# A change to a kernel

A Trainium2 kernel in raw Bass. Each change is traced through the code before it is run; then its result is given, and at the end why.

## The inputs

From the reference program:

~~~python
kernel_name = 'mk_flamingo_gated_d1_seqx_r4_1c551d'
~~~

The reference program's inputs, by name, type and shape:

~~~text
x: float32 [32, 128, 256]
ctx_768: float32 [32, 128, 192]
g_xattn: float32 [1]
g_ffn: float32 [1]
L0_xattn_Wq: float32 [256, 1024]
L0_xattn_Wk: float32 [192, 1024]
L0_xattn_Wv: float32 [192, 1024]
L0_xattn_Wo: float32 [1024, 256]
L0_xattn_bo: float32 [256]
L0_ffn_gate_w: float32 [8, 256]
L0_ffn_fc1_w: float32 [8, 1024, 256]
L0_ffn_fc1_b: float32 [8, 1, 1024]
L0_ffn_fc2_w: float32 [8, 1024, 256]
L0_ffn_fc2_b: float32 [8, 1, 256]
~~~

## The kernel

This version passes the check below. Parts that the changes do not touch are left out, as marked.

~~~python
import concourse.bass as bass
from concourse import mybir
from contextlib import ExitStack
P = 128
B, S, D, DE = 32, 128, 256, 192
HEADS, DH = 16, 64
INNER = HEADS * DH
E, H = 8, 1024
N = B * S
CAP = 2 * ((N + E - 1) // E)
EPS = 1e-5
SCALE = 1.0 / 8.0
GB = 4
NG = B // GB
TOK = GB * S
NP = HEADS // 2
DK = D // P
HALF = INNER // 2
R2 = DE - P
HK = H // P
EH = CAP // P
W = D + 2
BIG = 65536.0
V_AHEAD = 2
ROUND_UP = (20480 - 18656) // 4
LINE_UP = 64 // 4
def pass_gate(eng, sem):
    eng.sem_inc(sem, 1)
class Steps:
    def __init__(self, eng, sem):
        self.eng, self.sem, self.base, self.n = eng, sem, 0, 0
    def mark(self, ins):
        ins.then_inc(self.sem, 1)
        self.n += 1
        return self.n
    def after(self, n=None):
        self.eng.wait_ge(self.sem, self.base + (self.n if n is None else n))
    def enter(self, base):
        self.base, self.n = base, 0
STEPS = NG * NP
MISC = {2: ["O0", "O1"], 4: ["XA", "XB"], 5: ["LG"], 6: ["PR"]}
def misc_of(u):
    g, j = divmod(u, NP)
    if j == NP - 1:
        return ["FA", "FB"] if g < NG - 1 else []
    return MISC.get(j, []) if g > 0 else []
def gated_block(nc, x, ctxT, g_x, g_f, wq, wk, wv, wo, bo, gateT, fc1T, fc1b, fc2, fc2b, out):
    f32 = mybir.dt.float32
    disp = nc.dram_tensor("disp", [E * CAP, W], f32, kind="Internal").ap()
    x_v = x.rearrange("b p d -> p b d")
    out_v = out.rearrange("b p d -> p b d")
    out_rows = out.rearrange("b p d -> (b p) d")
    with ExitStack() as keep:
        def sem(name):
            return keep.enter_context(nc.semaphore(name))
        fixed = keep.enter_context(nc.sbuf_tensor("fixed", [P, W + 2], f32))
        blank, tanh_g = fixed[:, 0:W], fixed[:, W:W + 2]
        running = keep.enter_context(nc.sbuf_tensor("running", [P, 2, GB + 1, E], f32))
        ident = keep.enter_context(nc.sbuf_tensor("ident", [P, P], f32))
        first = keep.enter_context(nc.sbuf_tensor("first", [P, E, EH], f32))
        keep.enter_context(nc.sbuf_tensor("round_up", [P, ROUND_UP], f32))
        w1_raw = keep.enter_context(nc.sbuf_tensor("w1_raw", [P, DK, H], f32))
        w2_raw = keep.enter_context(nc.sbuf_tensor("w2_raw", [P, HK, D], f32))
        w1_split = [keep.enter_context(nc.sbuf_tensor(f"w1_split{n}", [P, DK, H], mybir.dt.float32r)) for n in range(2)]
        w2_split = [keep.enter_context(nc.sbuf_tensor(f"w2_split{n}", [P, HK, D], mybir.dt.float32r)) for n in range(2)]
        s_e0_lo = sem("e0_lo")
        shared = (s_e0_lo, first, blank, running, tanh_g, ident, w1_raw, w2_raw, w1_split, w2_split)
        block = keep.enter_context(nc.Block())
        with ExitStack() as ctx:
            attention(nc, ctx, block, sem, x_v, out_v, disp, ctxT, g_x, g_f, wq, wk, wv, wo, bo, gateT, fc1T, fc2, shared)
        with ExitStack() as ctx:
            experts(nc, ctx, block, sem, out_rows, disp, fc1T, fc1b, fc2, fc2b, shared)
def keep_warm(nc, bank, lhsT, rhs, count):
    for _ in range(count):
        nc.tensor.matmul(bank[:, 0:rhs.shape[-1]], lhsT, rhs, start=True, stop=True)
def load_expert(sp, fc1T, fc2, e, w1_raw, w2_raw, done_sem):
    sp.dma_start(w1_raw[:, :, :], fc1T[bass.ds(e, 1), :, :].rearrange("o (k p) h -> p (o k) h", p=P)).then_inc(done_sem, 16)
    sp.dma_start(w2_raw[:, :, :], fc2[bass.ds(e, 1), :, :].rearrange("o (k p) d -> p (o k) d", p=P)).then_inc(done_sem, 16)
def attention(nc, ctx, block, sem, x_v, out_v, disp, ctxT, g_x, g_f, wq, wk, wv, wo, bo, gateT, fc1T, fc2, shared):
    f32, f32r, i32, u32 = mybir.dt.float32, mybir.dt.float32r, mybir.dt.int32, mybir.dt.uint32
    ALU, ACT, AX = mybir.AluOpType, mybir.ActivationFunctionType, mybir.AxisListType.X
    def sb(name, shape, dt=f32):
        return ctx.enter_context(nc.sbuf_tensor(name, shape, dt))
    s_e0_lo, first, blank, running, tanh_g, ident, w1_raw, w2_raw, w1_split, w2_split = shared
    (wq_h, wq_l), (wo_h, wo_l) = w1_split, w2_split
    wk_h, wk_l, wk_d = (sb(n, [P, INNER], f32r) for n in ("wk_h", "wk_l", "wk_d"))
    wk_e = sb("wk_e", [P, INNER], f32r)
    wv_h, wv_l, wv_d = (sb(n, [P, INNER], f32r) for n in ("wv_h", "wv_l", "wv_d"))
    wv_e = sb("wv_e", [P, INNER], f32r)
    v_sb = sb("v_sb", [P, 2, GB, HALF])
    xT_h, xT_l = sb("xT_h", [P, DK, TOK], f32r), sb("xT_l", [P, DK, TOK], f32r)
    c_h, c_l, c_d, c_t = ([sb(f"{n}{par}", [P, TOK], f32r) for par in range(2)] for n in ("c_h", "c_l", "c_d", "c_t"))
    c_raw = sb("c_raw", [P, 2, TOK])
    work = sb("work", [P, 2 * 1024])
    probs = [work[:, 0:1024].rearrange("p (s k) -> p s k", s=8), sb("probs_odd", [P, 2 * GB, P])]
    xn2T = work[:, 1024:2048].rearrange("p (k t) -> p k t", k=DK)
    rows = sb("rows", [P, 3, GB, D])
    xn, xr, x1 = (rows[:, n] for n in range(3))
    flat_rows = rows.rearrange("p a b d -> p a (b d)")
    q_sb, k_sb = sb("q_sb", [P, TOK]), [sb(f"k_sb{par}", [P, TOK]) for par in range(2)]
    pT = sb("pT", [P, 2, TOK])
    sb("line_up", [P, LINE_UP])
    aT_h, aT_l = sb("aT_h", [P, NP, TOK], f32r), sb("aT_l", [P, NP, TOK], f32r)
    packed = sb("packed", [P, GB, W])
    xn2 = packed[:, :, 0:D]
    flat_packed = packed.rearrange("p b w -> p (b w)")
    wv_raw, wk_raw = [work[:, 0:INNER], flat_rows[:, 1]], [flat_rows[:, 2], flat_packed[:, 0:INNER]]
    tri, ones, iota = (sb(n, [P, P]) for n in ("tri", "ones", "iota"))
    bias_o = sb("bias_o", [P, D])
    gate_sb = sb("gate_sb", [P, DK, E])
    stats1, mv1, rstd1 = sb("stats1", [P, GB, 6]), sb("mv1", [P, GB, 2]), sb("rstd1", [P, GB])
    stats2, mv2, rstd2 = sb("stats2", [P, GB, 6]), sb("mv2", [P, GB, 2]), sb("rstd2", [P, GB])
    var1, var2, mhalf = sb("var1", [P, GB]), sb("var2", [P, GB]), sb("mhalf", [P, GB])
    negmax = sb("negmax", [P, 2, 8])
    sums = sb("sums", [P, 2, 8])
    rsum = sb("rsum", [P, 8])
    logits, top, topi = sb("logits", [P, GB, E]), sb("top", [P, GB, E]), sb("topi", [P, GB, E], u32)
    choice = sb("choice", [P, 2, GB])
    mask = sb("mask", [P, 2, GB, E])
    gdiff = sb("gdiff", [P, GB])
    place, loc, late, slot = sb("place", [P, 3, GB, E]), sb("loc", [P, 3, GB]), sb("late", [P, 2, GB]), sb("slot", [P, 2, GB])
    ranks = sb("ranks", [P, 2 * 2 * GB * E])
    slots = sb("slots", [P, 2, GB], u32)
    token = sb("token", [P, GB])
    rank = sb("rank", [P, E, EH])
    lower_half = sb("lower_half", [P, 1])
    def ps(name):
        return ctx.enter_context(nc.psum_tensor(name, [P, TOK], f32))
    key_bank, value_bank, query_bank, out_bank = ps("key_bank"), ps("value_bank"), ps("query_bank"), ps("out_bank")
    score = [ps("score0"), ps("score1")]
    probT = [ps("probT0"), ps("probT1")]
    (
        s_consts, s_wo_in, s_c_in, s_x_in, s_xr_in, s_small_in, s_w_hi,
        s_w_lo, s_tanh, s_bias_o, s_blank, s_q_ready, s_k_ready, s_v_ready, s_s_ready, s_pt_ready,
        s_av_ready, s_o_ready, s_xt_ready, s_lg_ready, s_pr_ready, s_packed, s_f_ready, s_at_hi,
        s_f_hi, s_q_done, s_k_done, s_v_done, s_pt_done0, s_pt_done1, s_at_split, s_f_split, s_negmax,
        s_exp, s_p_ready, s_o_done, s_xa_done, s_xb_done, s_lg_done, s_pr_done, s_first_done, s_stats1,
        s_rstd1, s_xn_ready, s_stats2, s_rstd2, s_xn2_ready, s_mask_ready, s_gdiff, s_gexp,
        s_slot_ready, s_blank_out, s_disp, s_disp_done, s_c_ready, s_xr_ready, s_x1_out, s_w_rest,
        s_dve_self, s_pool_self, s_dve_gate, s_pool_gate, s_e0_in, s_c0_hi, s_e0_hi,
    ) = (sem("a_" + name) for name in (
        "consts", "wo_in", "c_in", "x_in", "xr_in", "small_in", "w_hi",
        "w_lo", "tanh", "bias_o", "blank", "q_ready", "k_ready", "v_ready", "s_ready", "pt_ready",
        "av_ready", "o_ready", "xt_ready", "lg_ready", "pr_ready", "packed", "f_ready", "at_hi",
        "f_hi", "q_done", "k_done", "v_done", "pt_done0", "pt_done1", "at_split", "f_split", "negmax",
        "exp", "p_ready", "o_done", "xa_done", "xb_done", "lg_done", "pr_done", "first_done", "stats1",
        "rstd1", "xn_ready", "stats2", "rstd2", "xn2_ready", "mask_ready", "gdiff", "gexp",
        "slot_ready", "blank_out", "disp", "disp_done", "c_ready", "xr_ready", "x1_out", "w_rest",
        "dve_self", "pool_self", "dve_gate", "pool_gate", "e0_in", "c0_hi", "e0_hi",
    ))
    s_wv_in, s_wq_in, s_wk_in = ([sem(f"a_{n}_in{half}") for half in range(2)] for n in ("wv", "wq", "wk"))
    def misc_done(kind, g):
        return {
            "O0": (s_o_done, 2 * g - 1), "O1": (s_o_done, 2 * g), "XA": (s_xa_done, g), "XB": (s_xb_done, g),
            "LG": (s_lg_done, g), "PR": (s_pr_done, g),
            "FA": (s_f_split, 2 * g + 3), "FB": (s_f_split, 2 * g + 4),
        }[kind]
    def query_bank_free(u):
        kinds = misc_of(u - 1) if u else []
        return misc_done(kinds[0], (u - 1) // NP) if kinds else (s_q_done, u)
    def attended_bank(w):
        return key_bank if w == STEPS - 1 else out_bank
    @block.sync
    def _(sp):
        def load_x(g, dst, done_sem):
            sp.dma_start(rows[:, dst], x_v[:, bass.ds(g * GB, GB), :]).then_inc(done_sem, 16)
        def load_ctx(g):
            cols = bass.ds(g * TOK, TOK)
            sp.dma_start(c_raw[:, 0, :], ctxT[0:P, cols]).then_inc(s_c_in, 16)
            sp.dma_start(c_raw[0:R2, 1, :], ctxT[P:DE, cols]).then_inc(s_c_in, 16)
            sp.dma_start(c_raw[R2:P, 1, :], ctxT[P:DE, cols]).then_inc(s_c_in, 16)
        load_x(0, 0, s_x_in)
        load_ctx(0)
        def load_kv(w, dst, half, done_sem):
            cols = slice(half * HALF, (half + 1) * HALF)
            sp.dma_start(dst[:, 0:HALF], w[0:P, cols]).then_inc(done_sem, 16)
            sp.dma_start(dst[0:R2, HALF:INNER], w[P:DE, cols]).then_inc(done_sem, 16)
            sp.dma_start(dst[R2:P, HALF:INNER], w[P:DE, cols]).then_inc(done_sem, 16)
        for half in range(2):
            cols = slice(half * HALF, (half + 1) * HALF)
            load_kv(wv, wv_raw[half], half, s_wv_in[half])
            sp.dma_start(w1_raw[:, :, cols], wq[:, cols].rearrange("(k p) n -> p k n", p=P)).then_inc(s_wq_in[half], 16)
            load_kv(wk, wk_raw[half], half, s_wk_in[half])
        for k, (src, n) in enumerate(((g_x, 0), (g_f, 1))):
            sp.dma_start(tanh_g[:, n:n + 1], src.rearrange("(o n) -> o n", o=1).to_broadcast([P, 1])).then_inc(s_small_in, 16)
        sp.dma_start(bias_o[:, :], bo.rearrange("(o n) -> o n", o=1).to_broadcast([P, D])).then_inc(s_small_in, 16)
        sp.dma_start(gate_sb[:, :, :], gateT.rearrange("(k p) e -> p k e", p=P)).then_inc(s_small_in, 16)
        sp.dma_start(w2_raw[:, :, :], wo.rearrange("(j p) n -> p j n", p=P)).then_inc(s_wo_in, 16)
        def iteration(g, nxt, has_prev):
            if nxt is not None:
                sp.wait_ge(s_f_ready, 2 * g + 2)
                load_x(nxt, 0, s_x_in)
            if g < NG - 2:
                sp.wait_ge(s_c_ready, g + 2)
                load_ctx(g + 2)
            if has_prev:
                if not isinstance(g, int) or g > 1:
                    sp.wait_ge(s_o_done, 2 * g - 2)
                load_x(g - 1, 1, s_xr_in)
                store(g - 1, g)
        def store(g, whole):
            sp.wait_ge(s_stats2, whole)
            sp.dma_start(out_v[:, bass.ds(g * GB, GB), :], x1).then_inc(s_x1_out, 16)
        sp.wait_ge(s_c_ready, 1)
        load_ctx(1)
        iteration(0, 1, False)
        sp.wait_ge(s_blank, 1)
        sp.dma_start(disp.rearrange("(t p) w -> p t w", p=P),
                     blank[:, :].unsqueeze(1).to_broadcast([P, E * CAP // P, W])).then_inc(s_blank_out, 16)
        sp.wait_ge(s_w_lo, 2)
        sp.wait_ge(s_w_rest, 4)
        load_expert(sp, fc1T, fc2, 0, w1_raw, w2_raw, s_e0_in)
        iteration(1, 2, True)
        for g in range(2, NG - 1):
            iteration(g, g + 1, True)
        iteration(NG - 1, None, True)
        sp.wait_ge(s_o_done, 2 * NG - 2)
        load_x(NG - 1, 1, s_xr_in)
        store(NG - 1, NG + 1)
        sp.wait_ge(s_x1_out, 16 * NG)
        sp.wait_ge(s_disp_done, NG + 1)
        sp.wait_ge(s_x_in, 16 * NG)
        sp.wait_ge(s_c_in, 48 * NG)
    @block.gpsimd
    def _(pool):
        me = Steps(pool, s_pool_self)
        me.mark(nc.gpsimd.memset(ident[:, :], 0.0))
        me.mark(nc.gpsimd.memset(tri[:, :], 1.0))
        nc.gpsimd.memset(ones[:, :], 1.0)
        nc.gpsimd.memset(lower_half[:, :], 0.0)
        nc.gpsimd.memset(mhalf[:, :], -0.5)
        me.mark(nc.gpsimd.memset(running[:, :, :, :], 0.0))
        me.after()
        nc.gpsimd.affine_select(out=ident[:, :], in_=ident[:, :], compare_op=ALU.not_equal, fill=1.0, base=0,
                                pattern=[[-1, P]], channel_multiplier=1)
        nc.gpsimd.affine_select(out=tri[:, :], in_=tri[:, :], compare_op=ALU.is_gt, fill=0.0, base=0,
                                pattern=[[1, P]], channel_multiplier=-1)
        nc.gpsimd.affine_select(out=lower_half[:, :], in_=lower_half[:, :], compare_op=ALU.is_ge, fill=1.0, base=R2 - 1,
                                pattern=[[0, 1]], channel_multiplier=-1)
        nc.gpsimd.iota(iota[:, :], pattern=[[1, P]], base=0, channel_multiplier=0, allow_small_or_imprecise_dtypes=True)
        nc.gpsimd.iota(rank[:, :, :], pattern=[[0, E], [P, EH]], base=0, channel_multiplier=1,
                       allow_small_or_imprecise_dtypes=True)
        nc.gpsimd.memset(blank[:, 0:D], 0.0)
        nc.gpsimd.memset(blank[:, D:D + 1], float(N))
        nc.gpsimd.memset(blank[:, D + 1:W], 0.0).then_inc(s_blank, 1)
        me.mark(nc.gpsimd.iota(token[:, :], pattern=[[P, GB]], base=-TOK, channel_multiplier=1,
                               allow_small_or_imprecise_dtypes=True))
        me.after()
        pool.sem_inc(s_consts, 1)
        def copy(out_, in_):
            return nc.gpsimd.tensor_scalar(out_, in_, 1.0, 0.0, ALU.mult, ALU.add)
        def rstd(var_mv, var, r, ready, value, out_sem, b=slice(0, GB)):
            pool.wait_ge(ready, value)
            pass_gate(pool, s_pool_gate)
            me.mark(nc.gpsimd.tensor_scalar(var[:, b], var_mv[:, b, 1], EPS, None, ALU.add))
            me.after()
            nc.gpsimd.tensor_tensor(r[:, b], var[:, b], mhalf[:, b], ALU.pow).then_inc(out_sem, 1)
        def split_ctx(n):
            h, l, d, t = (tiles[n % 2] for tiles in (c_h, c_l, c_d, c_t))
            pool.wait_ge(s_c_in, 48 * (n + 1))
            pass_gate(pool, s_pool_gate)
            if n == 0:
                pool.wait_ge(s_c0_hi, 1)
            else:
                copy(h[:, :], c_raw[:, 0, :])
                me.mark(copy(t[:, :], c_raw[:, 1, :]))
                me.after()
            nc.gpsimd.tensor_tensor(l[:, :], c_raw[:, 0, :], h[:, :].bitcast(f32), ALU.subtract)
            me.mark(nc.gpsimd.tensor_scalar(t[:, :], t[:, :].bitcast(f32), lower_half[:, 0:1], 0.0, ALU.mult, ALU.add))
            me.after()
            nc.gpsimd.tensor_tensor(d[:, :], c_raw[:, 1, :], t[:, :].bitcast(f32), ALU.subtract).then_inc(s_c_ready, 1)
        rstd(mv1, var1, rstd1, s_stats1, 1, s_rstd1)
        split_ctx(0)
        def split(pieces):
            for h, l, full, r in pieces:
                me.mark(copy(h, full))
            me.after()
            for h, l, full, r in pieces[:-1]:
                me.mark(nc.gpsimd.tensor_tensor(l[r], full[r], h[r].bitcast(f32), ALU.subtract))
            me.after()
            h, l, full, r = pieces[-1]
            me.mark(nc.gpsimd.tensor_tensor(l[r], full[r], h[r].bitcast(f32), ALU.subtract))
            me.after()
            pool.sem_inc(s_w_rest, 1)
        cols, whole = slice(HALF, INNER), slice(0, P)
        pool.wait_ge(s_wv_in[1], 48)
        split([(wv_h[:, cols], wv_l[:, cols], wv_raw[1][:, 0:HALF], whole), (wv_d[:, cols], wv_e[:, cols], wv_raw[1][:, HALF:INNER], slice(R2, P))])
        pool.wait_ge(s_wq_in[1], 16)
        split([(wq_h[:, k, cols], wq_l[:, k, cols], w1_raw[:, k, cols], whole) for k in range(DK)])
        pool.wait_ge(s_wk_in[1], 48)
        split([(wk_h[:, cols], wk_l[:, cols], wk_raw[1][:, 0:HALF], whole), (wk_d[:, cols], wk_e[:, cols], wk_raw[1][:, HALF:INNER], slice(0, R2))])
        pool.wait_ge(s_wo_in, 16)
        split([(wo_h[:, j, :], wo_l[:, j, :], w2_raw[:, j, :], whole) for j in range(NP)])
        def add_bias(g):
            pool.wait_ge(s_xr_in, 16 * g)
            pool.wait_ge(s_bias_o, 1)
            for b in range(GB):
                last = nc.gpsimd.tensor_tensor(xr[:, b, :], xr[:, b, :], bias_o[:, :], ALU.add)
            last.then_inc(s_xr_ready, 1)
        def dispatch(g):
            pool.wait_ge(s_disp_done, g)
            pass_gate(pool, s_pool_gate)
            me.mark(nc.gpsimd.tensor_scalar(token[:, :], token[:, :], float(TOK), None, ALU.add))
            me.after()
            pass_gate(pool, s_pool_gate)
            copy(packed[:, :, D], token[:, :]).then_inc(s_packed, 1)
            pool.wait_ge(s_gexp, g)
            pool.wait_ge(s_slot_ready, g)
            pool.wait_ge(s_packed, g)
            pass_gate(pool, s_pool_gate)
            for j in range(2):
                for b in range(GB):
                    pool.indirect_dma_start(
                        out=disp[:, :], out_offset=bass.IndirectOffsetOnAxis(ap=slots[:, j, b:b + 1], axis=0),
                        in_=packed[:, b, :], in_offset=None,
                        bounds_check=E * CAP - 1, oob_is_err=False).then_inc(s_disp, 16)
        def dispatched(g):
            if isinstance(g, int) and g == 0:
                pool.wait_ge(s_blank_out, 16)
            else:
                pool.wait_ge(s_disp, 16 * 2 * GB * g)
            pool.sem_inc(s_disp_done, 1)
        def iteration(g, has_prev, has_next):
            if has_prev:
                add_bias(g)
            if has_next:
                rstd(mv1, var1, rstd1, s_stats1, g + 2, s_rstd1)
            if has_prev:
                rstd(mv2, var2, rstd2, s_stats2, g, s_rstd2)
            else:
                split_ctx(1)
            if g < NG - 2:
                pool.wait_ge(s_k_ready, NP * (g + 1))
                split_ctx(g + 2)
            if has_prev:
                dispatch(g)
            dispatched(g)
        def finish():
            add_bias(NG)
            for half in range(2):
                rstd(mv2, var2, rstd2, s_stats2, NG + half, s_rstd2, slice(2 * half, 2 * half + 2))
            dispatch(NG)
            dispatched(NG)
        pool.wait_ge(s_consts, 1)
        for g in range(NG):
            iteration(g, g > 0, g < NG - 1)
        finish()
    @block.tensor
    def _(pe):
        mm = nc.tensor.matmul
        pe.wait_ge(s_consts, 1)
        def query(u):
            c = slice((u % NP) * P, (u % NP + 1) * P)
            pe.wait_ge(*query_bank_free(u))
            if u % NP == 0:
                pe.wait_ge(s_f_split, 2 * (u // NP) + 2)
            if u == 0:
                pe.wait_ge(s_w_lo, 2)
            if u == NP // 2:
                pe.wait_ge(s_w_rest, 2)
            for k in range(DK):
                mm(query_bank[:, :], wq_h[:, k, c], xT_h[:, k, :], start=(k == 0), stop=False)
                mm(query_bank[:, :], wq_h[:, k, c], xT_l[:, k, :], start=False, stop=False)
                last = mm(query_bank[:, :], wq_l[:, k, c], xT_h[:, k, :], start=False, stop=(k == DK - 1))
            last.then_inc(s_q_ready, 1)
        def keys_main(i):
            g, j = divmod(i, NP)
            c = slice(j * P, (j + 1) * P)
            if i == 0:
                pe.wait_ge(s_v_done, V_AHEAD)
                pe.wait_ge(s_w_lo, 3)
            else:
                pe.wait_ge(s_k_done, i)
            if i == NP // 2:
                pe.wait_ge(s_w_rest, 3)
            if j == 0:
                pe.wait_ge(s_c_ready, g + 1)
            mm(key_bank[:, :], wk_h[:, c], c_h[g % 2][:, :], start=True, stop=False)
            mm(key_bank[:, :], wk_h[:, c], c_l[g % 2][:, :], start=False, stop=False)
            mm(key_bank[:, :], wk_l[:, c], c_h[g % 2][:, :], start=False, stop=False)
            mm(key_bank[:, :], wk_d[:, c], c_d[g % 2][:, :], start=False, stop=False)
        def keys_rest(i):
            g, j = divmod(i, NP)
            c = slice(j * P, (j + 1) * P)
            mm(key_bank[:, :], wk_e[0:R2, c], c_d[g % 2][0:R2, :], start=False, stop=True).then_inc(s_k_ready, 1)
        def values_main(bank, i):
            g, n = divmod(i, NP)
            b, half = n % GB, n // GB
            cols, keys = slice(half * HALF, (half + 1) * HALF), slice(b * P, (b + 1) * P)
            if n == 0:
                pe.wait_ge(s_c_ready, g + 1)
            if i == GB:
                pe.wait_ge(s_w_rest, 1)
            mm(bank[:, :], c_h[g % 2][:, keys], wv_h[:, cols], start=True, stop=False)
            mm(bank[:, :], c_h[g % 2][:, keys], wv_l[:, cols], start=False, stop=False)
            mm(bank[:, :], c_l[g % 2][:, keys], wv_h[:, cols], start=False, stop=False)
            mm(bank[:, :], c_d[g % 2][:, keys], wv_d[:, cols], start=False, stop=False)
        def values_rest(bank, i):
            g, n = divmod(i, NP)
            b, half = n % GB, n // GB
            cols, keys = slice(half * HALF, (half + 1) * HALF), slice(b * P, (b + 1) * P)
            mm(bank[:, :], c_t[g % 2][R2:P, keys], wv_e[R2:P, cols], start=False, stop=True).then_inc(s_v_ready, 1)
        def front(bank, k):
            for b in range(GB):
                last = nc.tensor.transpose(bank[:, b * P:(b + 1) * P], xn[:, b, k * P:(k + 1) * P], ident[:, :])
            last.then_inc(s_f_ready, 1)
        def transpose_probs(w):
            for hh in range(2):
                pe.wait_ge(s_p_ready, 2 * w + hh + 1)
                pe.wait_ge((s_pt_done0, s_pt_done1)[hh], w)
                for b in range(GB):
                    last = nc.tensor.transpose(probT[hh][:, b * P:(b + 1) * P], probs[w % 2][:, hh * GB + b, :], ident[:, :])
                last.then_inc(s_pt_ready, 1)
        def weigh_values(w):
            g, j = divmod(w, NP)
            bank = attended_bank(w)
            pe.wait_ge(s_v_done, NP * g + GB * (j // GB + 1))
            pe.wait_ge(s_pt_done0, w + 1)
            pe.wait_ge(s_pt_done1, w + 1)
            for b in range(GB):
                for hh in range(2):
                    cols = slice((j % 4) * P + hh * DH, (j % 4) * P + (hh + 1) * DH)
                    last = mm(bank[hh * DH:(hh + 1) * DH, b * P:(b + 1) * P], v_sb[:, j // 4, b, cols],
                              pT[:, hh, b * P:(b + 1) * P], start=True, stop=True)
            last.then_inc(s_av_ready, 1)
        def scores(u):
            pe.wait_ge(s_q_done, u + 1)
            pe.wait_ge(s_k_done, u + 1)
            pe.wait_ge(s_exp, 2 * u)
            for b in range(GB):
                for hh in range(2):
                    r, t = slice(hh * DH, (hh + 1) * DH), slice(b * P, (b + 1) * P)
                    last = mm(score[hh][:, t], q_sb[r, t], k_sb[u % 2][r, t], start=True, stop=True)
                    if b == GB - 1:
                        last.then_inc(s_s_ready, 1)
        def project_out(bank, g, b0):
            pe.wait_ge(s_w_rest, 4)
            pe.wait_ge(s_at_split, 8 * g - 1)
            for i in range(2):
                o, t = bank[:, i * D:(i + 1) * D], slice((b0 + i) * P, (b0 + i + 1) * P)
                for j in range(NP):
                    if i == 0 and j == NP - 1:
                        pe.wait_ge(s_at_split, 8 * g)
                    mm(o, aT_h[:, j, t], wo_h[:, j, :], start=(j == 0), stop=False)
                    mm(o, aT_h[:, j, t], wo_l[:, j, :], start=False, stop=False)
                    last = mm(o, aT_l[:, j, t], wo_h[:, j, :], start=False, stop=(j == NP - 1))
            last.then_inc(s_o_ready, 1)
        def misc(kind, bank, g):
            if kind in ("O0", "O1"):
                project_out(bank, g, 0 if kind == "O0" else 2)
            elif kind in ("XA", "XB"):
                pe.wait_ge(s_xn2_ready, g)
                k = 0 if kind == "XA" else 1
                for b in range(GB):
                    last = nc.tensor.transpose(bank[:, b * P:(b + 1) * P], xn2[:, b, k * P:(k + 1) * P], ident[:, :])
                last.then_inc(s_xt_ready, 1)
            elif kind == "LG":
                pe.wait_ge(s_xa_done, g)
                pe.wait_ge(s_xb_done, g)
                for b in range(GB):
                    for k in range(DK):
                        last = mm(bank[:, b * E:(b + 1) * E], xn2T[:, k, b * P:(b + 1) * P], gate_sb[:, k, :],
                                  start=(k == 0), stop=(k == DK - 1))
                last.then_inc(s_lg_ready, 1)
            elif kind == "PR":
                pe.wait_ge(s_mask_ready, g)
                flat = mask[:, :, :, :].rearrange("p j b e -> p (j b e)")
                mm(bank[:, 0:64], tri[:, :], flat, start=True, stop=True)
                mm(bank[:, 64:128], ones[:, :], flat, start=True, stop=True).then_inc(s_pr_ready, 1)
            else:
                if kind == "FA":
                    pe.wait_ge(s_xn_ready, g + 2)
                front(bank, 0 if kind == "FA" else 1)
        keep_warm(nc, key_bank, ident[:, :], ident[:, :], 16)
        pe.wait_ge(s_xn_ready, 1)
        front(query_bank, 0)
        front(out_bank, 1)
        pe.wait_ge(s_w_lo, 1)
        for i, bank in ((0, value_bank), (1, key_bank)):
            values_main(bank, i)
            values_rest(bank, i)
        def step(u):
            kinds, w, i = misc_of(u), u - 2, u + V_AHEAD
            if w >= 0:
                transpose_probs(w)
            query(u)
            if u == 0:
                keys_main(0)
                keys_rest(0)
                pe.wait_ge(s_v_done, 1)
                values_main(value_bank, i)
                keys_main(1)
# ... lines 493 to 515 left out
        def wait_warm(count):
            keep_warm(nc, key_bank, wk_h[:, 0:P], wk_h[:, 0:TOK], count)
# ... lines 518 to 546 left out
    def _(act):
        def high(out_, in_, scale=1.0):
            return nc.scalar.activation(out_, in_, ACT.Copy, scale=scale)
# ... lines 550 to 565 left out
        def attention_high(w):
            act.wait_ge(s_av_ready, w + 1)
            high(aT_h[:, w % NP, :], attended_bank(w)[:, :]).then_inc(s_at_hi, 1)
        def exponentials(w, hh):
            act.wait_ge(s_negmax, 2 * w + 1 + hh)
            for b in range(GB):
                c = hh * GB + b
                last = nc.scalar.activation(probs[w % 2][:, c, :], score[hh][:, b * P:(b + 1) * P], ACT.Exp,
                                            bias=negmax[:, w % 2, c:c + 1], accum_out=sums[:, w % 2, c:c + 1])
            last.then_inc(s_exp, 1)
        def keys_out(i):
            act.wait_ge(s_k_ready, i + 1)
            high(k_sb[i % 2][:, :], key_bank[:, :]).then_inc(s_k_done, 1)
        def values_out(i):
            g, n = divmod(i, NP)
            act.wait_ge(s_v_ready, i + 1)
            if g > 0 and n % GB == 0:
                act.wait_ge(s_av_ready, NP * (g - 1) + GB * (n // GB + 1))
            high(v_sb[:, n // GB, n % GB, :], value_bank[:, :]).then_inc(s_v_done, 1)
        def step(u):
# ... lines 586 to 597 left out
            if "PR" in kinds:
                act.wait_ge(s_gdiff, g)
                nc.scalar.activation(packed[:, :, D + 1], gdiff[:, :], ACT.Exp).then_inc(s_gexp, 1)
            if "FA" in kinds:
                for k in range(DK):
# ... lines 603 to 610 left out
        def finish():
# ... lines 612 to 622 left out
            act.wait_ge(s_gdiff, NG)
            nc.scalar.activation(packed[:, :, D + 1], gdiff[:, :], ACT.Exp).then_inc(s_gexp, 1)
            act.wait_ge(s_o_ready, 2 * NG)
            high(wo_h[:, :, :], w2_raw[:, :, :]).then_inc(s_e0_hi, 1)
# ... lines 627 to 630 left out
    def _(dve):
        me = Steps(dve, s_dve_self)
        V = nc.vector
        def low(out_, full, high_):
            return V.tensor_tensor(out_, full, high_.bitcast(f32), ALU.subtract)
        def row_stats(src, st, batches):
            for b in batches:
                last = me.mark(V.bn_stats(st[:, b, :], src[:, b, :]))
            return last
        def stats(src, st, mv, out_sem):
            whole_stats(row_stats(src, st, range(GB)), st, mv, out_sem)
        def whole_stats(n, st, mv, out_sem, batches=range(GB)):
            me.after(n)
            pass_gate(dve, s_dve_gate)
            for b in batches:
                last = V.bn_aggr(mv[:, b, :], st[:, b, :])
            last.then_inc(out_sem, 1)
        def normalise(dst, src, mv, r, out_sem, batches=range(GB)):
            for b in batches:
                last = V.tensor_scalar(dst[:, b, :], src[:, b, :], mv[:, b, 0:1], r[:, b:b + 1], ALU.subtract, ALU.mult)
            last.then_inc(out_sem, 1)
# ... lines 652 to 655 left out
        def low_kv(raw, l, h, d, e, r):
            low(l[:, 0:HALF], raw[:, 0:HALF], h[:, 0:HALF])
            low(e[r, 0:HALF], raw[r, HALF:INNER], d[r, 0:HALF]).then_inc(s_w_lo, 1)
        def first_values(b, bank):
            dve.wait_ge(s_v_ready, b + 1)
            V.tensor_copy(v_sb[:, 0, b, :], bank[:, :]).then_inc(s_v_done, 1)
# ... lines 662 to 690 left out
        def route_counts(g):
            n = me.mark(V.tensor_copy(running[:, :, 0, :], running[:, :, GB, :]))
            me.after(n)
            dve.wait_ge(s_pr_done, g)
            pr = ranks[:, :].rearrange("p (w j b e) -> p w j b e", w=2, j=2, b=GB)
            for b in range(GB):
                n = me.mark(V.tensor_tensor(running[:, :, b + 1, :], pr[:, 1, :, b, :], running[:, :, b, :], ALU.add))
                me.after(n)
# ... lines 699 to 718 left out
        def attention_low(w):
            dve.wait_ge(s_at_hi, w + 1)
            low(aT_l[:, w % NP, :], attended_bank(w)[:, :], aT_h[:, w % NP, :]).then_inc(s_at_split, 1)
        def maxima(w):
            for hh in range(2):
                dve.wait_ge(s_s_ready, 2 * w + 1 + hh)
                V.tensor_reduce(negmax[:, w % 2, hh * GB:(hh + 1) * GB],
                                score[hh][:, :].rearrange("p (i k) -> p i k", i=GB), axis=AX, op=ALU.max,
                                negate=True).then_inc(s_negmax, 1)
        def probs_out(w):
            for hh, pt_done in enumerate((s_pt_done0, s_pt_done1)):
                dve.wait_ge(s_pt_ready, 2 * w + 1 + hh)
                V.tensor_copy(pT[:, hh, :], probT[hh][:, :]).then_inc(pt_done, 1)
        def scale_probs(w, hh):
            c = slice(hh * GB, (hh + 1) * GB)
            dve.wait_ge(s_exp, 2 * w + 1 + hh)
            n = me.mark(V.reciprocal(rsum[:, c], sums[:, w % 2, c]))
            me.after(n)
            V.tensor_tensor(probs[w % 2][:, c, :], probs[w % 2][:, c, :],
                            rsum[:, c].unsqueeze(2).to_broadcast([P, GB, P]), ALU.mult).then_inc(s_p_ready, 1)
        def residual_start(g):
            dve.wait_ge(s_xr_ready, g)
            if not isinstance(g, int) or g > 1:
                dve.wait_ge(s_x1_out, 16 * g - 16)
        def residual(g, bank, n):
            dve.wait_ge(s_o_ready, 2 * g - 1 + n)
            V.scalar_tensor_tensor(out=x1[:, 2 * n:2 * n + 2, :], in0=bank[:, :].rearrange("p (b d) -> p b d", b=2),
                                   scalar=tanh_g[:, 0:1], in1=xr[:, 2 * n:2 * n + 2, :], op0=ALU.mult,
                                   op1=ALU.add).then_inc(s_o_done, 1)
            dve.wait_ge(s_o_done, 2 * g - 1 + n)
            return row_stats(x1, stats2, (2 * n, 2 * n + 1))
# ... lines 750 to 836 left out
def experts(nc, ctx, block, sem, out_rows, disp, fc1T, fc1b, fc2, fc2b, shared):
    f32, f32r, i32, u32 = mybir.dt.float32, mybir.dt.float32r, mybir.dt.int32, mybir.dt.uint32
    ALU, ACT, AX = mybir.AluOpType, mybir.ActivationFunctionType, mybir.AxisListType.X
    def sb(name, shape, dt=f32):
        return ctx.enter_context(nc.sbuf_tensor(name, shape, dt))
# ... lines 842 to 856 left out
    def ps(name):
        return ctx.enter_context(nc.psum_tensor(name, [P, TOK], f32))
# ... lines 859 to 874 left out
    EB = 2
    TURNS = E // EB
    @block.sync
    def _(sp):
        def load_bias(e, par):
            sp.dma_start(b1[par][:, :], fc1b[bass.ds(e, 1), :, :].rearrange("o p m -> p (o m)")).then_inc(biases[par], 16)
            sp.dma_start(b2[par][:, :], fc2b[bass.ds(e, 1), 0, :].to_broadcast([P, D])).then_inc(biases[par], 16)
# ... lines 882 to 894 left out
        def load_rows(e, half):
            src = disp_v[bass.ds(e, 1), half * TOK:(half + 1) * TOK, :]
            sp.dma_start(rows[half][:, :, :], src.rearrange("o (i p) w -> p (o i) w", p=P)).then_inc(rows_in[half], 16)
# ... lines 898 to 910 left out
        for half in range(2):
            sp.wait_ge(rows_in[half], 16 * (E + 1))
            sp.wait_ge(scatters[half], 16 * GB * E)
    @block.gpsimd
    def _(pool):
        def scatter(n, e, par, half):
# ... lines 917 to 928 left out
        def split_low(e, par):
            pool.wait_ge(s_w_hi, 2 * e - 1)
            for k in range(DK):
                nc.gpsimd.tensor_tensor(w1_l[par][:, k, :], w1_raw[:, k, :], w1_h[par][:, k, :].bitcast(f32), ALU.subtract)
            pool.wait_ge(s_w_hi, 2 * e)
            nc.gpsimd.tensor_tensor(w2_l[par][:, :, :], w2_raw[:, :, :], w2_h[par][:, :, :].bitcast(f32),
                                    ALU.subtract).then_inc(s_w_lo, 1)
        def step(e, par):
            split_low(e + 1, 1 - par)
            for half in range(2):
                scatter(2 * e + half, e, par, half)
# ... lines 940 to 949 left out
        def transpose_rows(loads, half):
            pe.wait_ge(rows_in[half], loads)
            for k in range(DK):
                for b in range(GB):
                    last = nc.tensor.transpose(rT[k][:, b * P:(b + 1) * P], rows[half][:, b, k * P:(k + 1) * P], ident[:, :])
                last.then_inc(s_rt_ready, 1)
# ... lines 956 to 984 left out
        def wait_warm(count):
            keep_warm(nc, down[0], w1_h[0][:, 0, 0:P], w1_h[0][:, 0, 0:TOK], count)
# ... lines 987 to 995 left out
        def split_high(e, par):
            act.wait_ge(s_w_in, 32 * e)
            nc.scalar.activation(w1_h[par][:, :, :], w1_raw[:, :, :], ACT.Copy).then_inc(s_w_hi, 1)
            nc.scalar.activation(w2_h[par][:, :, :], w2_raw[:, :, :], ACT.Copy).then_inc(s_w_hi, 1)
        def high_rows(n):
            for k in range(DK):
                act.wait_ge(s_rt_ready, 2 * n + k + 1)
                nc.scalar.activation(rT_h[:, k, :], rT[k][:, :], ACT.Copy).then_inc(s_rt_hi, 1)
# ... lines 1004 to 1027 left out
    def _(dve):
        me = Steps(dve, s_dve_self)
        V = nc.vector
# ... lines 1031 to 1046 left out
        def low_rows(n):
            for k in range(DK):
                dve.wait_ge(s_rt_hi, 2 * n + k + 1)
                V.tensor_tensor(rT_l[:, k, :], rT[k][:, :], rT_h[:, k, :].bitcast(f32), ALU.subtract).then_inc(s_rt_split, 1)
# ... lines 1051 to 1074 left out
def kernel(**inputs):
# ... lines 1076 to 1095 left out
    args = [nc.dram_tensor(k, v.shape, _mybir.dt.from_np(v.dtype), kind="ExternalInput").ap() for k, v in arrays.items()]
    out = nc.dram_tensor("out_dram", (B, S, D), _mybir.dt.float32, kind="ExternalOutput").ap()
# ... lines 1098 to 1101 left out
~~~

## The check

Each version is built for the chip and then run in the instruction-level simulator with its race detector on. The run must end, and the outputs must be finite and agree with the reference within bounds. A version can fail by a data race, a semaphore race, a deadlock, NaN or inf, wrong values, a read of memory that it has not written, or a refusal by the build. The simulator fills memory that was never written with NaN and refuses most reads of bytes that still belong to an earlier tile.

## Change 1, to the kernel above

~~~diff
--- before.py
+++ after.py
@@ -19,7 +19,7 @@
 R2 = DE - P
 HK = H // P
 EH = CAP // P
-W = D + 2
+W = D + 32
 BIG = 65536.0
 V_AHEAD = 2
 ROUND_UP = (20480 - 18656) // 4
~~~

### Trace

1. The single hunk alters `W = D + 2` (258) to `W = D + 32` (288). It touches `disp` `[E * CAP, W]`, `fixed` `[P, W + 2]` with its views `blank` and `tanh_g`, `packed` `[P, GB, W]` with its views `xn2` and `flat_packed`, the blank DMA, the indirect scatter, and the row loads in `experts`. No semaphore, PSUM bank or loop bound changes.

2. `fixed` is now 290 columns: `blank` is 0:288 and `tanh_g` is 288:290. `tanh_g[:, n:n + 1]` still lands at 288 and 289, disjoint from `blank`. Does the blanking cover the wider row? The memsets are `blank[:, 0:D]`, `blank[:, D:D + 1]` and `blank[:, D + 1:W]`, now 0:256, 256 and 257:288. All 288 columns are written before `s_blank` reaches 1, and the sync queue waits for it. The Pool cores each memset their own partitions, and the wait follows the increment of the last memset. This one closes.

3. `disp.rearrange("(t p) w -> p t w", p=P)` has 8192 rows, so t = 64, which equals `E * CAP // P`. The source is `[P, 64, 288]` and the shapes agree.

4. SBUF space in attention, in bytes. CAP is 1024 and EH is 8. Taking the kernel's own `ROUND_UP` figure, `w1_raw` began at 20480. Raw and split weights take 49152, giving 69632. The k and v weights take 32768 (102400), `v_sb` 16384 (118784), `xT` 8192 (126976), `c_*` 16384 (143360), `c_raw` 4096 (147456), `work` 8192 (155648), `probs_odd` 4096 (159744), `rows` 12288 (172032), q and k 6144 (178176), `pT` 4096 (182272), `line_up` 64 (182336), and `aT` 32768 (215104). `packed` was 4128 (219232).

5. The small tensors after it: tri/ones/iota 1536, bias 1024, gate 64, stats groups 288, var/mhalf 48, negmax/sums/rsum 160, logits/top/topi 384, choice/mask/gdiff 304, place/loc/late/slot 496, ranks 512, slots/token/rank/lower_half 308. That is 5124, ending at 224356, and roughly 160 more if small tensors are padded to 32 bytes. The growth is 120 in `fixed` and 480 in `packed`, so the end is about 225120. The Trainium skill's SBUF page gives 224 KiB active, 229376 bytes, with the descriptor scratch inside it. More than 4 KiB remains, so the allocation fits.

6. `experts` loads `rows[half][:, :, :]` from `disp_v` slices. The allocations and the use of the token and gate columns are in left-out lines, so whether they index by D or by W is not shown.

7. `flat_packed` is now 4 * 288 = 1152 columns, and `wk_raw[1]` is `flat_packed[:, 0:INNER]`, columns 0:1024. `load_kv` fills 0:512 on all partitions and 512:1024 on 0:R2 and R2:P. The weight staging stays in bounds.

8. Who writes all of a `packed` row before it is read? The reader in `dispatch` is `in_=packed[:, b, :]`, now 288 columns for each b. The visible writers are `xn2 = packed[:, :, 0:D]` (0:256), `copy(packed[:, :, D], token[:, :])` (256) and the Exp activation into `packed[:, :, D + 1]` (257). Columns 258:288 have no writer under that name.

9. Could the staged `wk` bytes cover them? In flat columns, the tail of row b is b * 288 + 258 to b * 288 + 287. For b = 0 it is 258..287, for b = 1 it is 546..575, and for b = 2 it is 834..863. All are below 1024, so they hold old `wk` values, finite and ordered by the early waits. For b = 3 it is 1122..1151. The staging stops at 1023, so those 30 columns are written by nothing printed.

10. Was this covered before the change? With W = 258 each row ended at column 257, the gate, so every scattered byte had a writer. The old row had no tail.

11. The first reach is `dispatch(1)`: after `s_gexp`, `s_slot_ready` and `s_packed` reach 1, the loop j = 0, b = 3 issues an indirect DMA whose source holds 120 never-written bytes per partition. No semaphore can repair that, and it happens on every schedule. Later dispatches repeat it. `finish` of the scalar queue writes only `D + 1` in its visible lines.

12. Would the values matter otherwise? They would land in `disp` columns 258:288 and be loaded into expert rows. The printed `transpose_rows` reads only `k * P:(k + 1) * P`, below 256, so the outputs might stay finite if the copy were tolerated. The read itself is already a fault under the check.

13. Weighing: space, bounds, blanking and ordering hold. The certain fault is the scatter reading `packed[:, 3, 258:288]`, never written. The forecast is a refusal for an unwritten read at the first dispatch; NaN reported on the way is the nearest alternative, and a pass is possible only if DMA sources are not examined.

Verdict before the run: it reads memory that it has not written, or goes out of bounds (chance of passing: 12 in 100).

### Result

The version read memory that it had not written, or went out of bounds.

~~~text
RuntimeError: Attempt to read data for sbuf tensor packed (id: 47) accessed memory that's partially uninitialized
~~~

## Trying a fix

Step 9 found it: sbuf tensor `packed` is partially uninitialized in `packed[:, 3, 258:288]`. A repair must write the tails before `dispatch(1)` reads them. Pool can do so after the last read of `wk_raw[1]`, whose bytes lie under three of the four tails.

~~~diff
--- before.py
+++ after.py
@@ -290,4 +290,5 @@
         pool.wait_ge(s_wk_in[1], 48)
         split([(wk_h[:, cols], wk_l[:, cols], wk_raw[1][:, 0:HALF], whole), (wk_d[:, cols], wk_e[:, cols], wk_raw[1][:, HALF:INNER], slice(0, R2))])
+        me.mark(nc.gpsimd.memset(packed[:, :, D + 2:W], 0.0))
         pool.wait_ge(s_wo_in, 16)
         split([(wo_h[:, j, :], wo_l[:, j, :], w2_raw[:, j, :], whole) for j in range(NP)])
~~~

The `wk` split ends with `me.after()`, so the staging reads are over before the memset. The marked memset is counted by the `wo` split's waits, long before the scatter. No printed line writes columns 258:288 later, and no space is added. The remaining risk is the left-out `experts` allocation: wider rows and shifted addresses may overlay attention tensors that are still in use, and a row tile may not follow `W`. Chance of passing: 72 in 100.

The patched version passed the check.

The run confirms that the tails are now defined and that the wider `experts` rows work in the simulator; the patched version was not run on a chip. The patch cures the fault and gives up no part of the change. The cause ties `packed[:, 3, 258:288]` to the message, which names only `packed`; the range comes from the code. The forecast's risk in `experts` was a guess at left-out lines. By the printed writers, row 3's tail alone would do.

## Why change 1 failed

The rule is the check's own: a version can fail by a read of memory that it has not written, and the scatter's source is the whole row `packed[:, b, :]`. Before the change the writers of columns 0:256, 256 and 257 filled that row completely.

On a chip the scatter would copy stale bytes into `disp` columns 258:288. The printed `transpose_rows` reads below 256, so no result appears to depend on them, though some `experts` lines are left out.

The trace in hindsight. The forecast was right. Steps 8 and 9 decided it and hold, though step 8 counts the view `xn2` as a writer and the instruction that writes through it stands in left-out lines. Step 11 placed the first reach at `dispatch(1)`, j = 0, b = 3, which the message fits but does not name. The base of 20480 in step 4 and the padding of "roughly 160" in step 5 were estimates; the run settles that the space sufficed, since the build finished. Step 6 left the row loads in `experts` open because of left-out lines, and the patched version settles them for the simulator.

To carry over. When a row-width constant grows, list the column ranges that writers fill in each buffer built from it, and compare them with every whole-row read such as a scatter source. Where the buffer doubles as staging, work out in flat columns which row tails the staging really reached.
